# A change to a kernel

A Trainium2 kernel in raw Bass. Each change is traced through the code before it is run; then its result is given, and at the end why.

## The inputs

From the reference program:

~~~python
kernel_name = 'mk_prb_d2_jaxref_r4_d173a2'
~~~

The reference program's inputs, by name, type and shape:

~~~text
L0_attn_x: float32 [8, 512, 256]
L0_attn_Wqkv: float32 [16, 256, 48]
L0_attn_bqkv: float32 [16, 48]
L0_attn_Wout: float32 [256, 256]
L0_attn_bout: float32 [256]
L0_ffn_gate_w: float32 [8, 256]
L0_ffn_gate_b: float32 [8]
L0_ffn_w1: float32 [8, 256, 352]
L0_ffn_b1: float32 [8, 352]
L0_ffn_w3: float32 [8, 256, 352]
L0_ffn_b3: float32 [8, 352]
L0_ffn_w2: float32 [8, 352, 256]
L0_ffn_b2: float32 [8, 256]
L0_ffn_sw1: float32 [256, 352]
L0_ffn_sb1: float32 [352]
L0_ffn_sw3: float32 [256, 352]
L0_ffn_sb3: float32 [352]
L0_ffn_sw2: float32 [352, 256]
L0_ffn_sb2: float32 [256]
L1_attn_Wz: float32 [4, 256, 64]
L1_attn_bz: float32 [4, 64]
L1_attn_Wh: float32 [4, 256, 64]
L1_attn_bh: float32 [4, 64]
L1_attn_Wg: float32 [256, 256]
L1_attn_bg: float32 [256]
L1_ffn_gate: float32 [8, 256]
L1_ffn_corr_bias: float32 [8]
L1_ffn_w1: float32 [8, 128, 128]
L1_ffn_w2: float32 [8, 128, 128]
L1_ffn_fc1_w: float32 [128, 256]
L1_ffn_fc2_w: float32 [256, 128]
L1_ffn_up_w: float32 [1024, 256]
L1_ffn_down_w: float32 [256, 1024]
~~~

## The kernel

This version passes the check below. Parts that the changes do not touch are left out, as marked.

~~~python
from contextlib import ExitStack
import concourse.bass as bass
from concourse import mybir
F32 = mybir.dt.float32
F16 = mybir.dt.float16
BF16 = mybir.dt.bfloat16
I32 = mybir.dt.int32
U32 = mybir.dt.uint32
ALU = mybir.AluOpType
ACT = mybir.ActivationFunctionType
AX = mybir.AxisListType
P = 128
NB, S, D = 8, 512, 256
T = NB * S
DC = D // P
TT = S // P
NH, HD = 16, 16
E = 8
EPS = 1e-5
H0 = 352
HT = [(0, 128), (128, 128), (256, 96)]
ETOK = 256
NX = E + 1
SHARED_TILES = T // ETOK
MIN_TILES = 2
USED_TILES = SHARED_TILES + 2 * T // ETOK
MAX_TILES = USED_TILES + MIN_TILES * E
MOST_TILES = T // ETOK
ROUTED_TILES = MAX_TILES - SHARED_TILES
# ... lines 30 to 36 stand in the diff
TAIL_PLACES = ETOK // P
PLACED_BY_DVE = 56
PLACED_A_TILE = 7
HEAD, TURN, ROUTED = "head", "turn", "routed"
LAT, INTER, UP = 128, 128, 1024
ACT_SQUARES = (0, 2, 4, 6)
POOL_LOWS = (4, 5, 6, 7)
EB = 4
RB = 4
AT_NORMALISE = 5
AT_STATISTICS = 2
RW = 2
RING = (("gate", "lat", "z0", "h0", "z1", "h1", "u0", "u1", "u2", "u3", "u4", "wT", "u5", "u6", "u7") + ("g0", "g1")
        + tuple(f"e{e}" for e in range(8)) + ("x0", "x1"))
STK, AUG = 96, 97
GH = 4
NG = NH // GH
GROUPS = NB * NG
LEAD = 2
A_UNITS = (((0, 1, 2, 3), 0), ((0, 1), 1), ((2, 3), 1), ((0,), 2), ((1,), 2), ((2,), 2), ((3,), 2),
           ((0,), 3), ((1,), 3), ((2,), 3), ((3,), 3))
AU = len(A_UNITS)
U = 3
P_COLS = ((0, 4 * P), (4 * P, 7 * P), (7 * P, 10 * P))
PCOLS = 10 * P
P_OFF = (0, 4 * P, 8 * P, 7 * P)
VW = 32
MASKED = -1e30
AT_X_T, AT_Q, AT_K, AT_OUT_T, AT_PROJ, AT_V, AT_LOGITS = (1, 3), (7, 27), (9, 30), (14, 17), (21, 25), (33, 37), 39
AT_STATS, AT_RSTD, AT_NORM, AT_XB = (21, 22), 24, (28, 29, 30, 31), 33
AT_SCORES, AT_CHOICE, AT_WEIGHTS, AT_RANK_SUMS, AT_RANKS = (4, 6), (7, 8), 10, 12, (15, 16, 18, 19, 20, 24)
AT_MAX = {0: (0, 1), 1: (2, 3)}
AT_VALUES, AT_COPY, AT_TURN, AT_DIVIDE = {5: (0, 3), 8: (1, 2)}, 11, 1, 2
def is_int(i, n):
    return isinstance(i, int) and i == n
class Signal:
    def __init__(self, nc, ctx, name, per_step):
        self.sem = ctx.enter_context(nc.semaphore(name))
        self.per = per_step
    def at(self, step, n=None):
        v = step * self.per + (self.per if n is None else n)
        return max(v, 0) if isinstance(v, int) else v
def three_products(pe, out, hi_a, lo_a, hi_b, lo_b, chunks, first=True, last=True):
    n = len(chunks)
    for x, c in enumerate(chunks):
        pe.matmul(out, hi_a(c), hi_b(c), start=first and x == 0, stop=False)
        pe.matmul(out, hi_a(c), lo_b(c), start=False, stop=False)
        mm = pe.matmul(out, lo_a(c), hi_b(c), start=False, stop=last and x == n - 1)
    return mm
def mix_phase(nc, x, w, dram, consts, route):
    with ExitStack() as ctx:
        def sb(name, shape, dt=F32):
            return ctx.enter_context(nc.sbuf_tensor(name, shape, dt))
        def ps(name, shape, dt=F32):
            return ctx.enter_context(nc.psum_tensor(name, shape, dt))
        def sig(name, per):
            return Signal(nc, ctx, name, per)
        identf, identb, ones_b, tri, iota8 = (consts[k] for k in ("identf", "identb", "ones_b", "tri", "iota8"))
        mask_qk = consts["mask_qk"]
        wqkv32 = sb("wqkv32", [P, DC, 3 * D])
        wout32 = sb("wout32", [P, DC, D])
        gate32 = sb("gate32", [P, DC, E])
        wqkv_hi, wqkv_lo = (sb(f"wqkv_{k}", [P, DC, 3 * D], F16) for k in ("hi", "lo"))
        wout_hi, wout_lo = (sb(f"wout_{k}", [P, DC, D], F16) for k in ("hi", "lo"))
        gate_hi, gate_lo = (sb(f"gate_{k}", [P, DC, E], F16) for k in ("hi", "lo"))
        bqk = sb("bqk", [P, 4])
        bq = sb("bq", [P, 2])
        bv_row = sb("bv_row", [P, D])
        bout_row = sb("bout_row", [P, D])
        gateb_row = sb("gateb_row", [P, E])
        ones16 = sb("ones16", [P, S], F16)
# ... lines 108 to 129 left out
        x1 = sb("x1", [P, TT, D])
# ... lines 131 to 210 left out
        def _(sp):
# ... lines 212 to 222 left out
            def store_xn(b):
                sp.wait_ge(xn_ready.sem, xn_ready.at(b))
                sp.dma_start(rows(dram["xn"], b), xn[:, :, :]).then_inc(xn_stored.sem, 16)
            def store_x1(b):
                sp.wait_ge(x1_ready.sem, x1_ready.at(b))
                sp.dma_start(rows(dram["x1"], b), x1[:, :, :]).then_inc(x1_stored.sem, 16)
            def store_hi(b, half):
                hi_rows = dram["qk_hi"].rearrange("(a m p) s -> p m a s", a=2, p=P)[:, half]
# ... lines 231 to 233 left out
            def load_stacks(b, half):
                u, heads = b % 2, slice(half * NH // 2, (half + 1) * NH // 2)
                lo_rows = dram["qk_lo"].rearrange("(a m p) s -> p m a s", a=2, p=P)[:, half]
# ... lines 237 to 250 left out
            def fetch_heads(u, heads, fetched):
                hi, lo = (dram[k].rearrange("(a h d) s -> a d h s", a=2, d=HD)[:, :, heads, :] for k in ("qk_hi", "qk_lo"))
# ... lines 253 to 265 left out
            for b in range(NB):
# ... lines 267 to 279 left out
                if b == 0:
                    tail = dram["y_routed"][(USED_TILES - SHARED_TILES) * ETOK:ROUTED_TILES * ETOK, :].rearrange("(p c) d -> p c d", p=P)
# ... lines 282 to 288 left out
        def _(pool):
# ... lines 290 to 297 left out
            def inverse_std(b):
                pool.wait_ge(dve_ln.sem, dve_ln.at(b))
                pool.tensor_tensor(var_eps[:, :], mv[:, :, 1], consts["eps_col"][:, 0:TT], ALU.add).then_inc(rstd_s.sem, 1)
                pool.wait_ge(rstd_s.sem, rstd_s.at(b, 1))
                pool.tensor_tensor(rstd[:, :], var_eps[:, :], minus_half[:, :], ALU.pow).then_inc(rstd_s.sem, 1)
            def x_bias(b):
                pool.wait_ge(x1_ready.sem, x1_ready.at(b - 3))
                pool.wait_ge(xn_ready.sem, xn_ready.at(b))
                pool.tensor_tensor(xb[:, b % 3, :, :], xr[:, :, :], bout_row[:, :].unsqueeze(1).to_broadcast([P, TT, D]),
                                   ALU.add).then_inc(xb_ready.sem, 1)
# ... lines 308 to 433 left out
        def _(dve):
# ... lines 435 to 468 left out
            def k_low(b, m, of):
                dve.wait_ge(qk_hi_s.sem, qk_hi_s.at(b, 2 * m + 2))
                dve.scalar_tensor_tensor(qk_lo[:, 2 + m, :], of[:, :], bqk[:, 2 + m:3 + m], qk_hi[:, 2 + m, :],
                                         ALU.add, ALU.subtract).then_inc(k_lo_s.sem, 1)
            def v_bias(b, g, of):
# ... lines 474 to 476 left out
                dve.tensor_tensor(v_aug[:, b % 2, 2 * g:2 * g + 2, :, 0:HD],
                                  of[:, :].rearrange("p (t h d) -> p t h d", t=2, d=HD),
                                  bv_row[:, :].rearrange("p (h d) -> p h d", d=HD).unsqueeze(1).to_broadcast([P, 2, NH, HD]),
                                  ALU.add).then_inc(v_ready.sem, 1)
# ... lines 481 to 490 left out
            def router_scores(b, part):
                if part == 0:
                    dve.wait_ge(ex_s.sem, ex_s.at(b))
                    done(b, 1, dve.tensor_reduce(exs[:, :], ex[:, :, :], AX.X, ALU.add))
                    done(b, 2, dve.reciprocal(exs[:, :], exs[:, :]))
                else:
                    done(b, 3, dve.tensor_tensor(scores[:, :, :], ex[:, :, :],
                                                 exs[:, :].unsqueeze(2).to_broadcast([P, TT, E]), ALU.mult))
                    done(b, 4, dve.tensor_tensor(biased[:, :, :], scores[:, :, :],
                                                 gateb_row[:, :].unsqueeze(1).to_broadcast([P, TT, E]), ALU.add))
            def router_choice(b, part):
# ... lines 502 to 509 left out
                else:
# ... lines 511 to 514 left out
                    done(b, 8, dve.tensor_tensor(member[:, :, :], onehot[:, :, 0, :], onehot[:, :, 1, :], ALU.add))
            def router_weights(b):
# ... lines 517 to 519 left out
                done(b, 10, dve.tensor_reduce(route["weights"][:, bass.ds(b * TT, TT), :], picked[:, :, :, :], AX.X, ALU.add))
            def router_ranks(b, part):
# ... lines 522 to 524 left out
                elif part <= 2:
                    for t in (2 * part - 2, 2 * part - 1):
                        done(b, 12 + t, dve.tensor_tensor(run[:, t + 1, :], run[:, t, :], tot[:, 1, t, :], ALU.add))
                elif part == 3:
                    done(b, 16, dve.tensor_tensor(ranks[:, :, :], tot[:, 0, :, :], run[:, 0:TT, :], ALU.add))
# ... lines 530 to 532 left out
                elif part == 4:
                    done(b, 18, dve.tensor_reduce(route["rank"][:, bass.ds(b * TT, TT), :], picked[:, :, :, :], AX.X, ALU.add))
# ... lines 535 to 551 left out
            def residual(b, g, of):
                dve.wait_ge(x1_stored.sem, x1_stored.at(b - 1))
                dve.wait_ge(proj_psum.sem, proj_psum.at(b, g + 1))
                dve.tensor_tensor(x1[:, 2 * g:2 * g + 2, :], of[:, :].rearrange("p (t n) -> p t n", t=2),
                                  xb[:, b % 3, 2 * g:2 * g + 2, :], ALU.add).then_inc(x1_ready.sem, 1)
# ... lines 557 to 634 left out
        def _(pe):
            def x_transposes(b, c, to):
# ... lines 637 to 640 left out
                elif b >= 1:
# ... lines 642 to 645 left out
            def q_products(b, m, to):
                if m == 0:
                    pe.wait_ge(xT_lo_s.sem, xT_lo_s.at(b))
                elif b >= 2:
                    pe.wait_ge(x1_ready.sem, x1_ready.at(b - 2, 1))
                elif b == 1:
# ... lines 652 to 655 left out
            def k_products(b, m, to):
                if m == 1 and b >= 2:
                    pe.wait_ge(x1_ready.sem, x1_ready.at(b - 2))
                elif m == 1 and b == 1:
# ... lines 660 to 663 left out
            def v_products(b, g, to):
                if b >= 1 and g == 0:
                    pe.wait_ge(q32_s.sem, q32_s.at(b))
                elif b >= 1:
# ... lines 668 to 688 left out
            def scores_q(g, i):
# ... lines 690 to 693 left out
                elif i == 0 and (g == 1 or g % 2 == 0):
# ... lines 695 to 740 left out
            def out_transposes(b, c, to):
# ... lines 742 to 744 left out
                elif c == 1 and b + 1 < NB:
# ... lines 746 to 844 left out
class Front:
    def __init__(self, nc, ctx):
# ... lines 847 to 854 left out
        self.xin = sb("xin", [P, TT, D])
        self.ysh = sb("ysh", [P, TT, D])
# ... lines 857 to 859 left out
        self.x2 = sb("x2", [P, 2, TT, D])
# ... lines 861 to 869 left out
        self.xin_loaded = sig("xin_loaded", 32)
        self.slot_s = sig("slot_s", 2)
        self.gathered = [sig(f"first_rows_gathered{t}", 32) for t in range(TT)]
        self.x2_base = sig("x2_base", 1)
# ... lines 874 to 880 left out
        self.tile_stored = sig("y_stored", 16)
def experts_phase(nc, w, dram, consts, route, packed, front):
# ... lines 883 to 886 left out
    with ExitStack() as ctx:
# ... lines 888 to 898 left out
        tail_rows = sb("tail_rows", [P, TAIL_TILES - 1, HALF, D])
# ... lines 900 to 936 left out
        rows_moved = sig("rows_moved", 1)
        x_loaded = sig("tile_loaded", 16 * HALF)
        tail_loaded = [sig(f"tail_loaded{t}", 16) for t in range(1, TAIL_TILES)]
        gT_psum = sig("gT_psum", 1)
        gT_hi_s = sig("gT_hi_s", 1)
        gT_lo_s = sig("gT_lo_s", 1)
        gu_psum = sig("gu_psum", HM)
        a1_s = sig("a1_s", HM)
        prod_s = sig("prod_s", HM)
        h_hi_s = sig("h_hi_s", HM)
        h_lo_s = sig("h_lo_s", HM)
        y_psum = sig("y_psum", HM)
        y_ready = sig("y_ready", 1)
        y_stored = front.tile_stored
        lane_placed = sig("lane_placed", 1)
        identh_s = front.identh_s
        lanes_half_s = sig("lanes_half_s", 1)
        column_placed = sig("column_placed", 1)
        placed = sig("placed", PLACED_A_TILE)
        tail_placed = sig("tail_placed", TAIL_PLACES)
        row_sum = sig("row_sum", 2 * TT)
        stats_s = sig("front_stats", TT)
        table_psum = sig("table_psum", 1)
        tokens_s = sig("tokens_s", 1)
        made = sig("slot_made", 9)
        slots = sig("slots", 15)
        pack_loaded = sig("pack_loaded", 16)
        pack_hi_s = sig("pack_hi_s", 1)
        def over_experts(eng, prologue, new_expert, tile, after_first, last, table, tail):
            prologue()
            new_expert(0, 0)
            tile(0, 0, None, HEAD)
            tile(1, 0, 0, HEAD)
            for i in range(2, HEAD_TILES - AHEAD):
                tile(i, 0, 0, HEAD)
            table()
            tile(HEAD_TILES - 2, 0, 0, TURN, 1)
            after_first(0, 0, HEAD_TILES - 2)
            tile(HEAD_TILES - 1, 0, 0, TURN)
            last(0, 0, HEAD_TILES - 2)
            eng.wait_ge(slots.sem, slots.at(0))
            with eng.Fori(0, E // 2) as half:
                for k in range(2):
                    first = eng.value_load(bounds[0:1, bass.ds(2 * half + k, 1)], min_val=0, max_val=ROUTED_TILES - MIN_TILES)
                    end = eng.value_load(bounds[0:1, bass.ds(2 * half + k + 1, 1)], min_val=MIN_TILES, max_val=ROUTED_TILES)
                    new_expert(2 * half + k + 1, 1 - k)
                    tile(first + HEAD_TILES, 1 - k, k, ROUTED, 2 * half + k + 2)
                    after_first(2 * half + k + 1, 1 - k, first + HEAD_TILES)
                    with eng.Fori(first + 1, end) as r:
                        tile(r + HEAD_TILES, 1 - k, 1 - k, ROUTED)
                    last(2 * half + k + 1, 1 - k, first + HEAD_TILES)
            after = eng.value_load(bounds[0:1, E:E + 1], min_val=MIN_TILES, max_val=ROUTED_TILES) + HEAD_TILES
            new_expert(E + 1, 1)
            for t in range(TAIL_TILES):
                tile(after + t, 1, min(t, 1), t)
            tail(after + (TAIL_TILES - 1), 1)
        def has_next(stage):
            return stage != TAIL_TILES - 1
        block = ctx.enter_context(nc.Block())
        @block.sync
        def _(sp):
            def row(t, e):
                return t[e] if isinstance(e, int) else t[bass.ds(e, 1)].rearrange("a m n -> (a m) n")
            def load_weights(e, u):
                sp.dma_start(w13_32[:, u, :, :], row(w["w13"], e).rearrange("(c p) n -> p c n", p=P)).then_inc(e_loaded.sem, 16)
                sp.dma_start(w2_32[:, u, 0:2, :], row(w["w2"], e)[0:2 * P, :].rearrange("(m p) n -> p m n", p=P)).then_inc(e_loaded.sem, 16)
                sp.dma_start(w2_32[0:HT[2][1], u, 2, :], row(w["w2"], e)[2 * P:H0, :]).then_inc(e_loaded.sem, 16)
            def load_biases(e, u):
                sp.dma_start(b13[:, u, :], row(w["b13"], e)).then_inc(b_loaded.sem, 16)
                sp.dma_start(b2[:, u, :], row(w["b2"], e)[0].partition_broadcast(P)).then_inc(b_loaded.sem, 16)
            def new_expert(e, u):
# ... lines 1008 to 1016 stand in the diff
                sp.nop(nofuse=True)
                sp.wait_ge(e_hi.sem, e_hi.at(e))
                sp.wait_ge(e_lo.sem, e_lo.at(e))
                sp.nop(nofuse=True)
                load_weights(e + 2, u)
            def token_rows(t):
                return t[0:S, :].rearrange("(t p) d -> p t d", p=P)
            def load_x(i):
                sp.wait_ge(gT_psum.sem, gT_psum.at(i, 0))
                for half in range(HALF):
                    sp.dma_start(xg[:, half, :], dram["xn"][bass.ds(i * ETOK + half * P, P), :]).then_inc(x_loaded.sem, 16)
            def store(i, to, at):
                sp.wait_ge(y_ready.sem, y_ready.at(i))
                sp.dma_start(to[bass.ds(at * ETOK, ETOK), :].rearrange("(t p) d -> p t d", p=P), y[:, :, :]).then_inc(y_stored.sem, 16)
            def load_pack(n):
                if not is_int(n, 0):
                    sp.wait_ge(pack_loaded.sem, pack_loaded.at(n - 1))
                cols = bass.ds(n * PACK_PART, PACK_PART)
                sp.dma_start(pack32[:, cols], w["pack"][:, cols]).then_inc(pack_loaded.sem, 16)
            def tile(i, u, before, stage, to_split=None):
                if stage == ROUTED:
                    store(i, dram["y_routed"], i - HEAD_TILES)
                    return
                if stage not in (HEAD, TURN):
                    store(i, dram["y"], HEAD_TILES + stage)
                    return
                if stage == HEAD:
                    load_x(i + AHEAD)
                load_pack(i)
                if before is not None:
                    store(i - 1, dram["y"], i - 1)
                if is_int(i, 0):
                    sp.wait_ge(e_loaded.sem, e_loaded.at(0))
                    load_weights(1, 1)
                    load_biases(1, 1)
                if is_int(i, 1):
                    sp.wait_ge(e_loaded.sem, e_loaded.at(1))
                    sp.wait_ge(e_hi.sem, e_hi.at(0))
                    sp.wait_ge(e_lo.sem, e_lo.at(0))
                    load_weights(2, 0)
                if is_int(i, HEAD_TILES - 1):
                    load_pack(PACK_PARTS - 1)
                    for t in range(1, TAIL_TILES):
                        rows = dram["xn"][(HEAD_TILES + t) * ETOK:(HEAD_TILES + t + 1) * ETOK, :]
                        sp.dma_start(tail_rows[:, t - 1, :, :], rows.rearrange("(h p) d -> p h d", p=P)).then_inc(tail_loaded[t - 1].sem, 16)
# ... lines 1062 to 1067 stand in the diff
                load_biases(0, 0)
                load_x(1)
            over_experts(sp, prologue, new_expert, tile, lambda e, u, first: None, last, lambda: None, lambda i, u: None)
            sp.nop(nofuse=True)
        @block.gpsimd
        def _(pool):
            def fetch(n, u, ahead):
                if ahead is None:
                    pool.wait_ge(rows_moved.sem, rows_moved.at(n - 2))
                    pool.nop(nofuse=True)
                pool.tensor_copy(token_now[:, u, :], tokens[:, bass.ds(n * HALF, HALF)]).then_inc(token_now_s.sem, 1)
                pool.wait_ge(token_now_s.sem, token_now_s.at(n))
                pool.nop(nofuse=True)
                for half in range(HALF):
                    pool.indirect_dma_start(fetched[:, u, half, :], None, dram["xn"],
                                            bass.IndirectOffsetOnAxis(token_now[:, u, half:half + 1], 0)).then_inc(gathered[u].sem, 16)
            def move(n, u, pair):
                pool.wait_ge(gathered[u].sem, gathered[u].at(pair))
                pool.wait_ge(gT_psum.sem, gT_psum.at(n + (HEAD_TILES - 1)))
                pool.nop(nofuse=True)
                pool.tensor_copy(xg[:, :, :], fetched[:, u, :, :]).then_inc(rows_moved.sem, 1)
            pool.iota(ids[:, :], [[P, T // P]], base=-T // 2, channel_multiplier=1,
                      allow_small_or_imprecise_dtypes=True).then_inc(made.sem, 1)
            pool.iota(lanes[:, :], [[1, P]], base=0, channel_multiplier=0, allow_small_or_imprecise_dtypes=True).then_inc(made.sem, 1)
            pool.iota(steps_i[:, :], [[ETOK, MOST_TILES]], base=0, channel_multiplier=0).then_inc(made.sem, 1)
            pool.iota(tail_steps[:, :], [[1, TAIL_PLACES]], base=0, channel_multiplier=0,
                      allow_small_or_imprecise_dtypes=True).then_inc(made.sem, 1)
            pool.memset(ones8[:, :], 1.0).then_inc(made.sem, 1)
            pool.memset(pos[:, T // P:T // P + TT, :], 0).then_inc(made.sem, 1)
            pool.memset(route["weights"][:, T // P:T // P + TT, :], 0.0).then_inc(made.sem, 1)
            pool.memset(front.minus_half[:, :], -0.5).then_inc(made.sem, 1)
            pool.memset(front.nothing[:, :], 0.0).then_inc(made.sem, 1)
            pool.wait_ge(made.sem, made.at(0))
            pool.wait_ge(slots.sem, slots.at(0))
            columns = ROUTED_SLOTS // P
            for t in range(T // P):
                for k in range(2):
                    ins = pool.tensor_scalar(in_lane[:, 2 * t + k, :], lanes[:, :], pos_f[:, 1, t, k:k + 1], None, ALU.is_equal)
            ins.then_inc(lane_placed.sem, 1)
            for t in range(PLACED_BY_DVE // 2, T // P):
                for k in range(2):
                    ins = pool.tensor_scalar(in_column[:, 2 * t + k, :], lanes[:, 0:columns], pos_f[:, 0, t, k:k + 1],
                                             ids[:, t:t + 1], ALU.is_equal, ALU.mult)
            ins.then_inc(column_placed.sem, 1)
            for k in range(TAIL_PLACES):
                pool.tensor_scalar(in_column[:, PLACES + k, :], lanes[:, 0:columns], tail_at[:, k:k + 1], tail_ids[:, k:k + 1],
                                   ALU.is_equal, ALU.mult).then_inc(tail_placed.sem, 1)
            end = pool.value_load(bounds[0:1, E:E + 1], min_val=MIN_TILES, max_val=ROUTED_TILES)
            pairs = (end + 2) // 2
# ... lines 1117 to 1122 stand in the diff
                    fetch(pair * 2 + (u + 2), u, None)
# ... lines 1124 to 1131 stand in the diff
            for t in range(TT):
                for k in range(2):
                    pool.indirect_dma_start(front.rows_k[:, t, k, :], None, dram["y_routed"],
                                            bass.IndirectOffsetOnAxis(front.slot[:, t, k:k + 1], 0)).then_inc(front.gathered[t].sem, 16)
            pool.wait_ge(front.dve_ln.sem, front.dve_ln.at(0))
            pool.tensor_tensor(front.var_eps[:, :], front.mv[:, :, 1], consts["eps_col"][:, 0:TT], ALU.add).then_inc(front.rstd_s.sem, 1)
            pool.tensor_tensor(front.minus_mean[:, :], front.nothing[:, :], front.mv[:, :, 0], ALU.subtract).then_inc(front.rstd_s.sem, 1)
            pool.wait_ge(front.rstd_s.sem, front.rstd_s.at(0, 2))
            pool.tensor_tensor(front.rstd[:, :], front.var_eps[:, :], front.minus_half[:, :], ALU.pow).then_inc(front.rstd_s.sem, 1)
            pool.wait_ge(front.rstd_s.sem, front.rstd_s.at(0, 3))
            pool.tensor_tensor(front.shift[:, :], front.minus_mean[:, :], front.rstd[:, :], ALU.mult).then_inc(front.rstd_s.sem, 1)
        @block.scalar
        def _(act):
            def split_in(e, u, c, first):
                act.wait_ge(e_loaded.sem, e_loaded.at(e))
                act.wait_ge(gu_psum.sem, gu_psum.at(first, 0))
                act.activation(w13_hi[:, u, c, :], w13_32[:, u, c, :], ACT.Copy).then_inc(e_hi.sem, 1)
            def split_out(e, u, first):
                act.wait_ge(y_psum.sem, y_psum.at(first, 0))
                act.activation(w2_hi[:, u, 0:2, :], w2_32[:, u, 0:2, :], ACT.Copy).then_inc(e_hi.sem, 1)
                act.activation(w2_hi[0:HT[2][1], u, 2, :], w2_32[0:HT[2][1], u, 2, :], ACT.Copy).then_inc(e_hi.sem, 1)
            def x_part(i):
                act.wait_ge(gT_psum.sem, gT_psum.at(i))
                act.wait_ge(gu_psum.sem, gu_psum.at(i, 0))
                act.activation(xT_hi[:, :, :], bank[3][:, :].rearrange("p (c t) -> p c t", c=DC), ACT.Copy).then_inc(gT_hi_s.sem, 1)
            def new_expert(e, u):
                act.wait_ge(b_loaded.sem, b_loaded.at(e))
            def bias1(i, u, m):
                M = HT[m][1]
                act.wait_ge(gu_psum.sem, gu_psum.at(i, m + 1))
                act.activation(a1[0:M, m, :], bank[m][0:M, 0:ETOK], ACT.Identity, bias=b13[0:M, u, m:m + 1]).then_inc(a1_s.sem, 1)
            def hidden(i, m):
                M = HT[m][1]
                act.wait_ge(prod_s.sem, prod_s.at(i, m + 1))
                act.wait_ge(y_psum.sem, y_psum.at(i - 1, m + 1))
                act.activation(h32[0:M, m, :], prod[0:M, m, :], ACT.Silu)
                act.activation(h_hi[0:M, m, :], prod[0:M, m, :], ACT.Silu).then_inc(h_hi_s.sem, 1)
            def pack_part(n):
                cols = bass.ds(n * PACK_PART, PACK_PART)
                act.wait_ge(pack_loaded.sem, pack_loaded.at(n))
                act.activation(pack_hi[:, cols], pack32[:, cols], ACT.Copy).then_inc(pack_hi_s.sem, 1)
            def tile(i, u, before, stage, to_split=None):
                bias1(i, u, 0)
                bias1(i, u, 1)
                if to_split is not None:
                    split_in(to_split, 1 - u, 0, i)
                if has_next(stage):
                    x_part(i + 1)
                bias1(i, u, 2)
                if stage == TAIL_TILES - 1:
                    first_normalise()
                for m in range(HM):
                    hidden(i, m)
                if stage in (HEAD, TURN) and not is_int(i, 0):
                    pack_part(i - 1)
                elif stage in range(2):
                    pack_part(HEAD_TILES - 1 + stage)
            def first_normalise():
                act.wait_ge(front.rstd_s.sem, front.rstd_s.at(0))
                for t in range(TT):
                    ins = act.activation(front.xn[:, t, :], front.x2[:, 0, t, :], ACT.Identity, bias=front.shift[:, t:t + 1],
                                         scale=front.rstd[:, t:t + 1])
                ins.then_inc(front.xn_ready.sem, 1)
            def tail(i, u):
                for c in range(DC):
                    act.wait_ge(front.xT_psum.sem, front.xT_psum.at(0, c + 1))
                    act.activation(front.xT_hi[:, c, :], front_bank[c][:, :], ACT.Copy).then_inc(front.xT_hi_s.sem, 1)
            def prologue():
                act.activation(identh[:, :], identf[:, :], ACT.Copy).then_inc(identh_s.sem, 1)
                x_part(0)
                for c in range(DC):
                    split_in(0, 0, c, 0)
                split_out(0, 0, 0)
            def after_first(e, u, first):
                split_in(e + 1, 1 - u, 1, first)
            def last(e, u, first):
                split_out(e + 1, 1 - u, first)
            over_experts(act, prologue, new_expert, tile, after_first, last, lambda: None, tail)
        @block.vector
        def _(dve):
            def split_in(e, u, c, first):
                dve.wait_ge(gu_psum.sem, gu_psum.at(first, 0))
                dve.wait_ge(e_hi.sem, e_hi.at(e, c + 1))
                dve.tensor_tensor(w13_lo[:, u, c, :], w13_32[:, u, c, :], w13_hi[:, u, c, :], ALU.subtract).then_inc(e_lo.sem, 1)
            def split_out(e, u, first):
                dve.wait_ge(y_psum.sem, y_psum.at(first, 0))
                dve.wait_ge(e_hi.sem, e_hi.at(e, DC + 1))
                dve.tensor_tensor(w2_lo[:, u, 0:2, :], w2_32[:, u, 0:2, :], w2_hi[:, u, 0:2, :], ALU.subtract).then_inc(e_lo.sem, 1)
                dve.wait_ge(e_hi.sem, e_hi.at(e))
                dve.tensor_tensor(w2_lo[0:HT[2][1], u, 2, :], w2_32[0:HT[2][1], u, 2, :], w2_hi[0:HT[2][1], u, 2, :],
                                  ALU.subtract).then_inc(e_lo.sem, 1)
            def x_part(i):
                dve.wait_ge(gT_hi_s.sem, gT_hi_s.at(i))
                dve.tensor_tensor(xT_lo[:, :, :], bank[3][:, :].rearrange("p (c t) -> p c t", c=DC), xT_hi[:, :, :],
                                  ALU.subtract).then_inc(gT_lo_s.sem, 1)
            def gated(i, u, m):
                M = HT[m][1]
                dve.wait_ge(a1_s.sem, a1_s.at(i, m + 1))
                dve.wait_ge(h_hi_s.sem, h_hi_s.at(i - 1, m + 1))
                dve.scalar_tensor_tensor(prod[0:M, m, :], bank[m][0:M, ETOK:2 * ETOK], b13[0:M, u, HM + m:HM + m + 1],
                                         a1[0:M, m, :], ALU.add, ALU.mult).then_inc(prod_s.sem, 1)
            def hidden_lo(i, m):
                M = HT[m][1]
                dve.wait_ge(h_hi_s.sem, h_hi_s.at(i, m + 1))
                dve.tensor_tensor(h_lo[0:M, m, :], h32[0:M, m, :], h_hi[0:M, m, :], ALU.subtract).then_inc(h_lo_s.sem, 1)
            def new_expert(e, u):
                dve.wait_ge(b_loaded.sem, b_loaded.at(e))
            def total_y(i, u):
                dve.wait_ge(y_psum.sem, y_psum.at(i))
                dve.wait_ge(y_stored.sem, y_stored.at(i, 0))
                for half in range(HALF):
                    ins = dve.tensor_tensor(y[:, half, :], bank[4 + half][:, 0:D], b2[:, u, :], ALU.add)
                ins.then_inc(y_ready.sem, 1)
            def tile(i, u, before, stage, to_split=None):
                gated(i, u, 0)
                gated(i, u, 1)
                if to_split is not None:
                    split_in(to_split, 1 - u, 0, i)
                if has_next(stage):
                    x_part(i + 1)
                gated(i, u, 2)
                for m in range(HM):
                    hidden_lo(i, m)
                if before is not None:
                    total_y(i - 1, before)
                if stage == HEAD and i < PLACED_BY_DVE // PLACED_A_TILE:
                    place(i)
                if stage in (HEAD, TURN) and not is_int(i, 0):
# ... lines 1260 to 1269 stand in the diff
            def pack_part(n):
                cols = bass.ds(n * PACK_PART, PACK_PART)
                dve.wait_ge(pack_hi_s.sem, pack_hi_s.at(n))
                dve.tensor_tensor(pack_lo[:, cols], pack32[:, cols], pack_hi[:, cols], ALU.subtract)
            def place(i):
                if i == 0:
                    dve.wait_ge(lanes_half_s.sem, lanes_half_s.at(0))
                for n in range(PLACED_A_TILE * i, PLACED_A_TILE * (i + 1)):
                    dve.tensor_scalar(in_column[:, n, :], lanes_half[:, 0:ROUTED_SLOTS // P], pos_f[:, 0, n // 2, n % 2:n % 2 + 1],
                                      ids[:, n // 2:n // 2 + 1], ALU.is_equal, ALU.mult).then_inc(placed.sem, 1)
            def first_slots(b):
                tiles = bass.ds(b * TT, TT)
                dve.tensor_copy(front.slot[:, :, :], pos[:, tiles, :]).then_inc(front.slot_s.sem, 1)
                dve.tensor_copy(front.wk[:, :, :], route["weights"][:, tiles, :]).then_inc(front.slot_s.sem, 1)
            def first_sums(t):
                dve.wait_ge(front.slot_s.sem, front.slot_s.at(0))
                dve.wait_ge(front.x2_base.sem, front.x2_base.at(0))
                dve.wait_ge(front.gathered[t].sem, front.gathered[t].at(0))
                for k in range(2):
                    if k:
                        dve.wait_ge(row_sum.sem, 2 * t + 1)
                    dve.scalar_tensor_tensor(front.x2[:, 0, t, :], front.rows_k[:, t, k, :], front.wk[:, t, k:k + 1], front.x2[:, 0, t, :],
                                             ALU.mult, ALU.add).then_inc(row_sum.sem, 1)
                dve.wait_ge(row_sum.sem, 2 * t + 2)
                dve.bn_stats(front.stats[:, t, :], front.x2[:, 0, t, :]).then_inc(stats_s.sem, 1)
            def first_statistics():
                dve.wait_ge(stats_s.sem, stats_s.at(0))
                dve.nop(nofuse=True).then_inc(front.x2_sum.sem, 2)
                for t in range(TT):
                    ins = dve.bn_aggr(front.mv[:, t, :], front.stats[:, t, :])
                ins.then_inc(front.dve_ln.sem, 2)
            def tail(i, u):
                for c in range(DC):
                    dve.wait_ge(front.xT_hi_s.sem, front.xT_hi_s.at(0, c + 1))
                    dve.tensor_tensor(front.xT_lo[:, c, :], front_bank[c][:, :], front.xT_hi[:, c, :],
                                      ALU.subtract).then_inc(front.xT_lo_s.sem, 1)
                total_y(i, u)
                first_slots(1)
            def done(n, ins):
                ins.then_inc(slots.sem, 1)
                dve.wait_ge(slots.sem, n)
            def find_slots():
                dve.wait_ge(made.sem, made.at(0))
                dve.tensor_copy(tail_ids[:, :], ids[:, HEAD_TILES * HALF:(HEAD_TILES + 1) * HALF])
                done(1, dve.tensor_copy(steps[:, :], steps_i[:, :]))
                done(2, dve.tensor_tensor(above[:, :, :], route["run"][:, 0, :].unsqueeze(2).to_broadcast([P, E, MOST_TILES]),
                                          steps[:, :].unsqueeze(1).to_broadcast([P, E, MOST_TILES]), ALU.is_gt))
                done(3, dve.tensor_reduce(tiles[:, :], above[:, :, :], AX.X, ALU.add))
                done(4, dve.tensor_scalar(tiles[:, :], tiles[:, :], float(MIN_TILES), None, ALU.max))
                done(5, dve.tensor_tensor_scan(ends[:, :], ones8[:, :], tiles[:, :], 0.0, ALU.mult, ALU.add))
                done(6, dve.tensor_tensor(starts[:, :], ends[:, :], tiles[:, :], ALU.subtract))
                dve.tensor_copy(bounds[:, 0:E], starts[:, :])
                done(7, dve.tensor_copy(bounds[:, E:E + 1], ends[:, E - 1:E]))
                done(8, dve.tensor_scalar(starts[:, :], starts[:, :], float(ETOK), None, ALU.mult))
                done(9, dve.tensor_tensor(base[:, :, :, :].rearrange("p t k e -> p (t k) e"),
                                          route["onehot"][:, :, :, :].rearrange("p t k e -> p (t k) e"),
                                          starts[:, :].unsqueeze(1).to_broadcast([P, 2 * T // P, E]), ALU.mult))
                done(10, dve.tensor_reduce(posf[:, :, :], base[:, :, :, :], AX.X, ALU.add))
                done(11, dve.tensor_tensor(pos[:, 0:T // P, :], posf[:, :, :], route["rank"][:, :, :], ALU.add))
                dve.tensor_scalar(pos_part[:, 0, :, :], pos[:, 0:T // P, :], 7, None, ALU.logical_shift_right)
                done(12, dve.tensor_scalar(pos_part[:, 1, :, :], pos[:, 0:T // P, :], P - 1, None, ALU.bitwise_and))
                done(13, dve.tensor_copy(pos_f[:, :, :, :], pos_part[:, :, :, :]))
                done(14, dve.tensor_scalar(ends[:, :], ends[:, :], float(HALF), None, ALU.mult))
                done(15, dve.tensor_scalar(tail_at[:, :], tail_steps[:, :], ends[:, E - 1:E], None, ALU.add))
                dve.tensor_copy(lanes_half[:, :], lanes[:, :]).then_inc(lanes_half_s.sem, 1)
                first_slots(0)
            def prologue():
                find_slots()
                x_part(0)
                for c in range(DC):
# ... lines 1340 to 1345 left out
            def table():
                n = ROUTED_SLOTS // P
                dve.wait_ge(table_psum.sem, 1)
                dve.tensor_scalar(tokens[:, :], bank[0][:, 0:n], float(T // 2), None, ALU.add).then_inc(tokens_s.sem, 1)
# ... lines 1350 to 1352 left out
        def _(pe):
            def x_transposes(i, loaded, t=0):
# ... lines 1355 to 1357 left out
                elif loaded:
                    pe.wait_ge(x_loaded.sem, x_loaded.at(i))
                else:
                    pe.wait_ge(rows_moved.sem, rows_moved.at(i - HEAD_TILES))
# ... lines 1362 to 1387 left out
            def tile(i, u, before, stage, to_split=None):
# ... lines 1389 to 1391 left out
                if has_next(stage):
                    x_transposes(i + 1, stage == HEAD or is_int(i, HEAD_TILES - AHEAD), stage + 1 if stage in range(TAIL_TILES) else 0)
                gate_up(i, u, 2)
                if stage == 1:
# ... lines 1396 to 1398 left out
                if stage == TAIL_TILES - 1:
# ... lines 1400 to 1409 left out
            def table():
# ... lines 1411 to 1416 left out
                pe.wait_ge(prod_s.sem, prod_s.at(HEAD_TILES - AHEAD - 1))
# ... lines 1418 to 1434 left out
PACK_PARTS = HEAD_TILES + 1
# ... lines 1436 to 1438 left out
def layer1_phase(nc, w, dram, consts, route, packed, front, out):
    w_hi, w_lo = packed
    with ExitStack() as ctx:
# ... lines 1442 to 1454 left out
        xin, ysh, rows_k, slot, wk, x2 = front.xin, front.ysh, front.rows_k, front.slot, front.wk, front.x2
# ... lines 1456 to 1490 left out
        xin_loaded, slot_s, x2_base, x2_sum = front.xin_loaded, front.slot_s, front.x2_base, front.x2_sum
# ... lines 1492 to 1537 left out
        y_stored = sig("l1_y_stored", 16)
# ... lines 1539 to 1564 left out
        def _(sp):
# ... lines 1566 to 1568 left out
            def next_rows(b, u):
                sp.wait_ge(x2_base.sem, x2_base.at(b, 0))
                sp.dma_start(xin[:, :, :], rows(dram["x1"], b)).then_inc(xin_loaded.sem, 16)
                sp.dma_start(ysh[:, :, :], rows(dram["y"], b)).then_inc(xin_loaded.sem, 16)
            def store(b, u):
                sp.wait_ge(y_ready.sem, y_ready.at(b))
                sp.dma_start(rows(out, b), y[:, :, :]).then_inc(y_stored.sem, 16)
            def step(b, u, before, more):
# ... lines 1577 to 1579 left out
                sp.dma_start(dram["wT"], wT[:, :]).then_inc(wT_stored.sem, 16)
# ... lines 1581 to 1583 left out
                sp.dma_start(w_bc[:, :, :], dram["wT"].partition_broadcast(P)).then_inc(w_bc_loaded.sem, 16)
# ... lines 1585 to 1590 left out
            sp.wait_ge(y_stored.sem, y_stored.at(NB - 1))
        @block.gpsimd
        def _(pool):
            def gather(b):
# ... lines 1595 to 1597 left out
                for t in range(TT):
                    for k in range(2):
                        pool.indirect_dma_start(rows_k[:, t, k, :], None, dram["y_routed"],
                                                bass.IndirectOffsetOnAxis(slot[:, t, k:k + 1], 0)).then_inc(gathered.sem, 16)
            def base(b, u):
                pool.wait_ge(xin_loaded.sem, xin_loaded.at(b))
                pool.wait_ge(y_ready.sem, y_ready.at(b - 1, 0))
                pool.tensor_tensor(x2[:, u, :, :], xin[:, :, :], ysh[:, :, :], ALU.add).then_inc(x2_base.sem, 1)
            def inverse_std(b):
                pool.wait_ge(dve_ln.sem, dve_ln.at(b))
                pool.wait_ge(xn_ready.sem, xn_ready.at(b - 1))
                pool.tensor_tensor(var_eps[:, :], mv[:, :, 1], consts["eps_col"][:, 0:TT], ALU.add).then_inc(rstd_s.sem, 1)
# ... lines 1610 to 1630 left out
        def _(act):
            act.wait_ge(loaded.sem, loaded.at(0))
            act.wait_ge(neg_bz_s.sem, 1)
            def normalise(b, u):
                act.wait_ge(rstd_s.sem, rstd_s.at(b))
                for t in range(TT):
                    ins = act.activation(xn[:, t, :], x2[:, u, t, :], ACT.Identity, bias=shift[:, t:t + 1], scale=rstd[:, t:t + 1])
# ... lines 1638 to 1715 left out
        def _(dve):
# ... lines 1717 to 1724 left out
            def sums(b, u, k):
                if k == 0:
                    dve.wait_ge(slot_s.sem, slot_s.at(b))
                    dve.wait_ge(x2_base.sem, x2_base.at(b))
# ... lines 1729 to 1731 left out
                for t in range(TT):
                    ins = dve.scalar_tensor_tensor(x2[:, u, t, :], rows_k[:, t, k, :], wk[:, t, k:k + 1], x2[:, u, t, :],
                                                   ALU.mult, ALU.add)
                ins.then_inc(x2_sum.sem, 1)
            def statistics(b, u):
                dve.wait_ge(x2_sum.sem, x2_sum.at(b))
                dve.wait_ge(rstd_s.sem, rstd_s.at(b - 1))
                for t in range(TT):
                    ins = dve.bn_stats(stats[:, t, :], x2[:, u, t, :])
# ... lines 1741 to 1753 left out
            def router_groups(b):
                dve.wait_ge(sc_s.sem, sc_s.at(b))
                done(b, 1, dve.tensor_tensor(sfc[:, :, :], sc[:, :, :], corr[:, :].unsqueeze(1).to_broadcast([P, TT, E]), ALU.add))
                g4 = sfc[:, :, :].rearrange("p t (g s) -> p (t g) s", s=E // 2)
                dve.tensor_tensor(pairs[:, :, 0:3], g4[:, :, 0:3], g4[:, :, 1:4], ALU.add)
                dve.tensor_tensor(pairs[:, :, 3:5], g4[:, :, 0:2], g4[:, :, 2:4], ALU.add)
                done(b, 2, dve.tensor_tensor(pairs[:, :, 5:6], g4[:, :, 0:1], g4[:, :, 3:4], ALU.add))
                done(b, 3, dve.tensor_reduce(gscore[:, :, :].rearrange("p t g -> p (t g)"), pairs[:, :, :], AX.X, ALU.max))
                done(b, 4, dve.tensor_tensor(gmask[:, :, 0:1], gscore[:, :, 0:1], gscore[:, :, 1:2], ALU.is_ge))
                done(b, 5, dve.tensor_scalar(gmask[:, :, 1:2], gmask[:, :, 0:1], -1.0, 1.0, ALU.mult, ALU.add))
# ... lines 1764 to 1778 left out
            def router_weights(b):
                done(b, 10, dve.tensor_tensor(chosen[:, :, :], onehot[:, 0, :, :], onehot[:, 1, :, :], ALU.add))
                done(b, 11, dve.tensor_tensor(chosen[:, :, :], chosen[:, :, :], sc[:, :, :], ALU.mult))
                done(b, 12, dve.tensor_reduce(total[:, :], chosen[:, :, :], AX.X, ALU.add))
                done(b, 13, dve.tensor_scalar(total[:, :], total[:, :], 1e-20, None, ALU.add))
                done(b, 14, dve.reciprocal(total[:, :], total[:, :]))
                done(b, 15, dve.tensor_tensor(weight[:, :, :], chosen[:, :, :], total[:, :].unsqueeze(2).to_broadcast([P, TT, E]), ALU.mult))
            def inject_h(b, c):
                dve.wait_ge(h_psum.sem, h_psum.at(b, c + 1))
                dve.wait_ge(zs_s.sem, zs_s.at(b, c + 1))
                dve.scalar_tensor_tensor(inject[:, c, :], ring(f"h{c}")[:, :], bias[:, BH + c:BH + c + 1], zs[:, c, :],
                                         ALU.add, ALU.mult).then_inc(inject_s.sem, 1)
            def scan(b, c):
                dve.wait_ge(inject_s.sem, inject_s.at(b, c + 1))
                dve.wait_ge(keep_s.sem, keep_s.at(b, c + 1))
                dve.tensor_tensor_scan(hT[:, c, :], keep[:, c, :], inject[:, c, :], 0.0, ALU.mult, ALU.add).then_inc(hT_s.sem, 1)
# ... lines 1795 to 1819 left out
            def total_y(b, u):
                dve.wait_ge(y_stored.sem, y_stored.at(b, 0))
                for t in range(TT):
                    dve.wait_ge(out_psum.sem, out_psum.at(b, t + 1))
                    dve.tensor_tensor(y[:, t, :], out_bank[t][:, 0:D], x2[:, u, t, :], ALU.add).then_inc(y_ready.sem, 1)
# ... lines 1825 to 1873 left out
        def _(pe):
# ... lines 1875 to 1885 left out
            def up(b, n):
                if n == 0:
                    pe.wait_ge(inject_s.sem, inject_s.at(b, 1))
                elif n == 1:
                    pe.wait_ge(keep_s.sem, keep_s.at(b))
                elif n == 2:
                    pe.wait_ge(inject_s.sem, inject_s.at(b))
                elif n < 5:
                    wait_up_read(pe, b, n - 3)
                elif n < 7:
# ... lines 1896 to 1906 left out
            def expert(b, e):
                if e == 0:
                    wait_up_read(pe, b, NU - 1)
                elif e <= DC:
# ... lines 1911 to 1997 left out
def build(nc, ins, out):
    with ExitStack() as ctx:
# ... lines 2000 to 2002 left out
        dram = {"x1": nc.dram_tensor("x1_dram", (T, D), F32).ap(),
                "xn": nc.dram_tensor("xn_dram", (T, D), F32).ap(),
                "qk_hi": nc.dram_tensor("qk_hi_dram", (2 * D, S), F16).ap(),
                "qk_lo": nc.dram_tensor("qk_lo_dram", (2 * D, S), F16).ap(),
                "y": nc.dram_tensor("y_dram", (T, D), F32).ap(),
                "y_routed": nc.dram_tensor("y_routed_dram", (ROUTED_TILES * ETOK, D), F32).ap(),
                "wT": nc.dram_tensor("wT_dram", (E, S), F32).ap()}
# ... lines 2010 to 2013 left out
        mix_phase(nc, ins["x"], ins, dram, consts, route)
        packed = [sb(f"pack_{k}", [P, PACKED], F16) for k in ("hi", "lo")]
        front = Front(nc, ctx)
        experts_phase(nc, ins, dram, consts, route, packed, front)
        layer1_phase(nc, ins, dram, consts, route, packed, front, out)
# ... lines 2019 to 2063 left out
~~~

## The check

Each version is built for the chip and then run in the instruction-level simulator with its race detector on. The run must end, and the outputs must be finite and agree with the reference within bounds. A version can fail by a data race, a semaphore race, a deadlock, NaN or inf, wrong values, a read of memory that it has not written, or a refusal by the build. The simulator fills memory that was never written with NaN and refuses most reads of bytes that still belong to an earlier tile.

## Change 1, to the kernel above

~~~diff
--- before.py
+++ after.py
@@ -30,7 +30,7 @@
 AHEAD = 2
 FETCHED_AHEAD = 4
 SLOTS = (MAX_TILES + FETCHED_AHEAD) * ETOK
-TAIL_TILES = 5
+TAIL_TILES = 6
 HEAD_TILES = SHARED_TILES - TAIL_TILES
 ROUTED_SLOTS = SLOTS + (TAIL_TILES - SHARED_TILES) * ETOK
 PLACES = 2 * T // P
@@ -1008,9 +1008,6 @@
                 if is_int(e, 0):
                     return
                 if is_int(e, E + 1):
-                    sp.wait_ge(y_stored.sem, y_stored.at(HEAD_TILES - 1))
-                    sp.dma_start(front.xin[:, :, :], token_rows(dram["x1"])).then_inc(front.xin_loaded.sem, 16)
-                    sp.dma_start(front.ysh[:, :, :], token_rows(dram["y"])).then_inc(front.xin_loaded.sem, 16)
                     return
                 load_biases(e + 1, 1 - u)
                 sp.wait_ge(e_loaded.sem, e_loaded.at(e + 1))
@@ -1062,6 +1059,9 @@
             def last(e, u, first):
                 if is_int(e, 0):
                     store(HEAD_TILES - 1, dram["y"], HEAD_TILES - 1)
+                    sp.wait_ge(y_stored.sem, y_stored.at(HEAD_TILES - 1))
+                    sp.dma_start(front.xin[:, :, :], token_rows(dram["x1"])).then_inc(front.xin_loaded.sem, 16)
+                    sp.dma_start(front.ysh[:, :, :], token_rows(dram["y"])).then_inc(front.xin_loaded.sem, 16)
             def prologue():
                 load_x(0)
                 load_weights(0, 0)
@@ -1117,6 +1117,8 @@
             pool.wait_ge(tokens_s.sem, 1)
             for u in range(2):
                 fetch(u, u, True)
+            pool.wait_ge(front.xin_loaded.sem, front.xin_loaded.at(0))
+            pool.tensor_tensor(front.x2[:, 0, :, :], front.xin[:, :, :], front.ysh[:, :, :], ALU.add).then_inc(front.x2_base.sem, 1)
             with pool.Fori(0, pairs) as pair:
                 for u in range(2):
                     move(pair * 2 + u, u, pair)
@@ -1124,8 +1126,6 @@
             for u in range(2):
                 pool.wait_ge(gathered[u].sem, gathered[u].at(pairs))
             pool.nop(nofuse=True)
-            pool.wait_ge(front.xin_loaded.sem, front.xin_loaded.at(0))
-            pool.tensor_tensor(front.x2[:, 0, :, :], front.xin[:, :, :], front.ysh[:, :, :], ALU.add).then_inc(front.x2_base.sem, 1)
             pool.wait_ge(front.slot_s.sem, front.slot_s.at(0))
             pool.wait_ge(y_stored.sem, y_stored.at(end + (HEAD_TILES - 1)))
             pool.nop(nofuse=True)
@@ -1260,10 +1260,10 @@
                     pack_part(i - 1)
                 elif stage in range(2):
                     pack_part(HEAD_TILES - 1 + stage)
-                elif stage == 2:
+                elif stage == TAIL_TILES - 3:
                     first_sums(0)
                     first_sums(1)
-                elif stage == 3:
+                elif stage == TAIL_TILES - 2:
                     first_sums(2)
                     first_sums(3)
                     first_statistics()
~~~

### Trace

1. The hunks, in order.
   - `TAIL_TILES` goes from 5 to 6. It feeds `HEAD_TILES`, `ROUTED_SLOTS`, `tail_rows`, `tail_loaded`, `PACK_PARTS` and the stage tests.
   - SP `new_expert(E + 1)` loses the wait on `y_stored` and the loads of `front.xin` and `front.ysh`.
   - SP `last(0)` gains that wait and those loads, after `store(HEAD_TILES - 1, ...)`.
   - The Pool queue gains the `xin_loaded` wait and the `x2` add before `pool.Fori(0, pairs)`.
   - The same Pool pair is removed after the loop.
   - On DVE, `first_sums` moves to stages `TAIL_TILES - 3` and `TAIL_TILES - 2`.

2. Constants. `SHARED_TILES` = 4096/256 = 16, so `HEAD_TILES` falls from 11 to 10. `USED_TILES` is 48, `MAX_TILES` 64 and `SLOTS` 68·256. `ROUTED_SLOTS` becomes 58·256, which is 116 columns against 114 and still within the 128 of `lanes`. `tail_rows` grows from 8192 to 10240 bytes per partition. The total cannot be formed from the printed allocations.

3. Does the shorter head still place everything? HEAD stages are tiles 0, 1 and `range(2, 8)`, that is 0..7. `place(i)` runs for i < 56/7 = 8, so all eight calls still happen, the last in tile 7, before `table()`. Covered.

4. Pack parts: `PACK_PARTS` = 11. HEAD and TURN tiles 1..9 split parts 0..8, and stages 0 and 1 split parts 9 and 10, so the count matches. How `PACK_PART` follows from it is in lines left out.

5. DVE stages: 6 − 3 = 3 and 6 − 2 = 4 take the sums; stage 5 is the last tile, where ACT calls `first_normalise`. Stages 0 and 1 keep `pack_part`, so no stage matches two branches.

6. The moved loads read `dram["x1"]` and rows 0..511 of `dram["y"]`, which are tiles 0 and 1. `y_stored.at(9)` = 160 is ten stores of 16, so those rows would have landed. The data side closes on that wait; when it can be met is the next matter.

7. Who raises `y_ready` to 10, which SP needs in `store(9, ...)`? `total_y` is called in `tile` under `if before is not None: total_y(i - 1, before)`, and in `tail`. Tile 0 has `before` None, tile 1 totals 0, and tile 9 totals 8. After tile 9 `y_ready` stands at 9. The tenth increment comes from `total_y(9, 0)`, in the first routed tile, `tile(first + HEAD_TILES, 1 - k, k, ROUTED, ...)` with first = 0 and k = 0. DVE reaches it only after `gated(10, ...)` and `hidden_lo(10, ...)`.

8. What must happen for that tile to run? PE in tile 9 (stage TURN) has a next tile and calls `x_transposes(10, False, 0)`: the stage is not HEAD and 9 is not `HEAD_TILES - AHEAD` = 8. Its printed branch is `pe.wait_ge(rows_moved.sem, rows_moved.at(i - HEAD_TILES))`, so `rows_moved` must reach 1. This wait precedes even `gate_up(9, u, 2)`, so the third hidden chunk of tile 9 waits behind it too.

9. Who raises `rows_moved`? Only `move`, through `pool.tensor_copy(xg[:, :, :], fetched[:, u, :, :]).then_inc(rows_moved.sem, 1)`, inside the Pool loop. The new `pool.wait_ge(front.xin_loaded.sem, front.xin_loaded.at(0))` stands ahead of that loop and wants 32.

10. Could `xin_loaded` reach 32 earlier? In this phase its increments come from the two DMAs in SP `last(0)`, issued after `wait_ge(y_stored.sem, 160)`. The printed layer-1 loads belong to a later phase. Before the loop Pool makes only `fetch(0)` and `fetch(1)`; those gather into `fetched` and raise `token_now_s` and `gathered`, never `rows_moved`.

11. The chain returns to its start: Pool waits for `xin_loaded` = 32; SP waits for `y_ready` = 10; DVE waits for PE; PE waits for `rows_moved` = 1; Pool has not reached `move(0)`. In the old order Pool did all its moves first, and SP loaded `xin` only at the final `new_expert`, so the chain was open.

12. Can the unseen lines break it? `last` on DVE is left out, but SP's own `store` counting pairs one `total_y` with each tile, and the tile 9 product is itself held back by step 8. No schedule frees it, because each engine meets these waits in its own program order.

13. Weighing: the space growth and pack division stay open on unseen lines and carry little weight. The cycle over Pool, SP, DVE and PE at the turn into the routed tiles is certain whenever the kernel runs. The forecast is a hang before the first routed tile.

Verdict before the run: it deadlocks (chance of passing: 3 in 100).

### Result

The version deadlocked.

~~~text
DeadlockException: Deadlock detected!
simulate(): machine quiescent with 39 timeline(s) still parked — deadlock:
  core 0 I-11095: parked on SemWait { wait: SyncWait { sync_type: semaphore, id: 182, ant_name: Some("rows_moved"), wait_mode: sem_ge_imm, wait_value: Some(1), wait_reg: None }, receive_overhead_ns: 29 }
  core 0 I-821
~~~

## Trying a fix

Steps 8, 9 and 11 found it: `I-11095`, parked on `rows_moved` for value 1, is PE's likely wait before the first `move`. The message is cut after `I-821`. Pool's `xin_loaded` wait must follow the loop; SP's earlier loads can stay, since they need only `y_ready` 10.

~~~diff
--- before.py
+++ after.py
@@ -1118,6 +1118,4 @@
             for u in range(2):
                 fetch(u, u, True)
-            pool.wait_ge(front.xin_loaded.sem, front.xin_loaded.at(0))
-            pool.tensor_tensor(front.x2[:, 0, :, :], front.xin[:, :, :], front.ysh[:, :, :], ALU.add).then_inc(front.x2_base.sem, 1)
             with pool.Fori(0, pairs) as pair:
                 for u in range(2):
@@ -1127,4 +1125,6 @@
                 pool.wait_ge(gathered[u].sem, gathered[u].at(pairs))
             pool.nop(nofuse=True)
+            pool.wait_ge(front.xin_loaded.sem, front.xin_loaded.at(0))
+            pool.tensor_tensor(front.x2[:, 0, :, :], front.xin[:, :, :], front.ysh[:, :, :], ALU.add).then_inc(front.x2_base.sem, 1)
             pool.wait_ge(front.slot_s.sem, front.slot_s.at(0))
             pool.wait_ge(y_stored.sem, y_stored.at(end + (HEAD_TILES - 1)))
~~~

`move(0)` now needs only its gather and `gT_psum`, so tile 10 can run, `y_ready` reaches 10, and SP's store and loads follow. The first routed tile needs weights 2 and biases 1, both issued in head tiles 0 and 1, so SP's new wait closes no cycle. The build reached simulation, which settles space. The division of the pack into 11 parts rests on left-out lines and is the main risk; stages 3 and 4 look safe. Chance of passing: 84 in 100.

The patched version stopped with an error in the simulator.

~~~text
RuntimeError: Attempt to wait on semaphore #101 l1_y_stored but uncleared and last updated by const_made
~~~

### A second try, on top of the first

The first fault is gone: this message names a layer-1 semaphore, and a fault it hid now shows. Semaphore 101 was last updated as `const_made` and was not cleared before `l1_y_stored`, its new name, was waited on. Semaphore numbers are thus handed out again. With `TAIL_TILES` at 6, `tail_loaded` makes five signals instead of four, the only count of signals that the change alters. That likely moves layer 1's numbers one place, onto the one `const_made` had. Its set-up is not printed, so it cannot be cleared there. A repair must give one semaphore back inside `experts_phase`. `lanes_half_s` fits: its single increment follows `done(15, ...)` on DVE. It can be the sixteenth count of `slots`. Sharing a `tail_loaded` signal would rest on PE waits that are not printed.

~~~diff
--- before.py
+++ after.py
@@ -951,5 +951,4 @@
         lane_placed = sig("lane_placed", 1)
         identh_s = front.identh_s
-        lanes_half_s = sig("lanes_half_s", 1)
         column_placed = sig("column_placed", 1)
         placed = sig("placed", PLACED_A_TILE)
@@ -960,5 +959,6 @@
         tokens_s = sig("tokens_s", 1)
         made = sig("slot_made", 9)
-        slots = sig("slots", 15)
+        slots = sig("slots", 16)
+        lanes_half_s = slots
         pack_loaded = sig("pack_loaded", 16)
         pack_hi_s = sig("pack_hi_s", 1)
~~~

The phase again makes as many semaphores as the passing kernel, so layer 1 should get its former numbers. Waits on `slots.at(0)` now ask for 16, which DVE supplies right after count 15 without waiting for another engine; the `done` waits keep their values, and `place(0)` still waits for the copy. A different numbering rule would defeat this. Wrong values from the 11-part pack split also remain possible, since the run stopped before comparing outputs. Chance of passing: 80 in 100.

The patched version passed the check.

The patched version passed, with six tail tiles and SP's early loads kept; it was not run on a chip. The ring is cured. The renumbering rule stays a guess at left-out lines: `const_made` is still not cleared, and its number is only no longer met.

The patch gives up Pool's early add. Waits on `slots` now also cover the `lanes_half` copy.

Three statements in the tries are too strong:

- "need only `y_ready` 10" leaves out that the loads also follow `sp.wait_ge(y_stored.sem, y_stored.at(HEAD_TILES - 1))`.
- Pool's wait "must follow the loop" is too strict, since it need not: rows 0 to 511 need `y_stored.at(1)`, so loads issued before `store(8, ...)` could feed an early add (not run).
- That the semaphore "must" come from `experts_phase` is untested.

## Why change 1 failed

The rule of the first fault is the code's: waits hold in each engine's program order. Before the change Pool finished its moves before it asked for `front.xin`, so no move waited on loads that themselves needed a tile fed by a later move. The Trainium skill's page on debugging hangs lists an unsatisfiable set of semaphore waits as a cause, so a chip would hang too (not run).

The second fault has another rule: a semaphore handed out again must start from a cleared count.

The trace in hindsight. The forecast was right. Steps 7 to 10 decided it, and they hold. Step 11 has the right ring but names a later wait of SP than the one it parks on. DVE in tile 9 stops at `x_part(10)`, before `total_y(8, 0)`, so `y_ready` stays at 8 and SP already waits for 9 in `store(8, ...)`.

Recounted: 16 − 6 = 10 head tiles; `y_stored.at(9)` = 160; 58·256/128 = 116 columns; `tail_rows` 5·2·256·4 = 10240 bytes; `PACK_PARTS` 11.

Steps 4 and 12 leaned on left-out lines (`PACK_PART`, DVE's `last`) and said so. The deadlock settles step 12. The pass of the patched version, which keeps `TAIL_TILES` at 6, settles step 4 and the space left open in step 2.

Step 1 named `tail_loaded` among the things that the constant feeds, but no step counted its extra semaphore. The second message likely came from that count.

To carry over. When a wait is moved ahead of a loop on one engine, follow its producer back through every engine and check that no link needs something that this engine signals only after the wait, in the loop or behind it. When a constant sizes a list of semaphores, count them too.
